# Dependency declarations on the MoE dispatch scatters, and an earlier clearing of the second group's row buffer

A Trainium2 kernel in Tile, reviewed for correctness before it was run.

## The reference

~~~python
import numpy as np
import jax
import jax.numpy as jnp
def _softmax(x, axis=-1):
    return jax.nn.softmax(x, axis=axis)
def _gelu(x):
    return jax.nn.gelu(x, approximate=True)
def _silu(x):
    return jax.nn.silu(x)
def _sigmoid(x):
    return jax.nn.sigmoid(x)
def _layernorm(x, axis=-1, eps=1e-05):
    m = jnp.mean(x, axis=axis, keepdims=True)
    v = jnp.var(x, axis=axis, keepdims=True)
    return (x - m) / jnp.sqrt(v + eps)
def _scatter_add(tgt, idx, src, axis=0):
    return tgt.at[idx].add(src)
def _segment_sum(src, seg, n):
    return jax.ops.segment_sum(src, seg, n)
kernel_name = 'mk_seq_preln_d1_jaxref_r4_e22d92'
def setup_inputs(seed: int=0):
    np.random.seed(seed)
    _w = jnp.asarray
    def _L0_attn_setup():
        import jax, jax.numpy as jnp
        import numpy as np
        NUM_HEADS = 16
        EMBED_DIM = 256
        def _linear_attention(x, Wq, bq, Wk, bk, Wv, bv, Wo, bo):
            B, S, D = x.shape
            H = NUM_HEADS
            hd = D // H
            v = (x @ Wv + bv).reshape(B, S, H, hd)
            q = (x @ Wq + bq).reshape(B, S, H, hd)
            k = (x @ Wk + bk).reshape(B, S, H, hd)
            q = jax.nn.elu(q) + 1.0
            k = jax.nn.elu(k) + 1.0
            qT = q.transpose(1, 0, 2, 3)
            kT = k.transpose(1, 0, 2, 3)
            vT = v.transpose(1, 0, 2, 3)
            s0 = jnp.zeros((B, H, hd, hd), dtype=x.dtype)
            z0 = jnp.zeros((B, H, hd), dtype=x.dtype)
            def step(carry, qkv):
                s, z = carry
                q_i, k_i, v_i = qkv
                s = s + jnp.einsum('bhd,bhm->bhdm', k_i, v_i)
                z = z + k_i
                qs = jnp.einsum('bhd,bhdm->bhm', q_i, s)
                qz = jnp.einsum('bhd,bhd->bh', q_i, z)[..., None]
                return ((s, z), qs / (qz + 1e-06))
            (_, _), values = jax.lax.scan(step, (s0, z0), (qT, kT, vT))
            values = values.transpose(1, 0, 2, 3).reshape(B, S, D)
            return values @ Wo + bo
        key = jax.random.key(seed)
        ks = jax.random.split(key, 6)
        B, S, D = (4, 512, EMBED_DIM)
        sc = 1.0 / np.sqrt(D)
        return {'x': jax.random.normal(ks[0], (B, S, D), dtype=jnp.float32), 'mask': jnp.ones((B, S), dtype=jnp.int32), 'Wq': jax.random.normal(ks[1], (D, D), dtype=jnp.float32) * sc, 'bq': jnp.zeros((D,), dtype=jnp.float32), 'Wk': jax.random.normal(ks[2], (D, D), dtype=jnp.float32) * sc, 'bk': jnp.zeros((D,), dtype=jnp.float32), 'Wv': jax.random.normal(ks[3], (D, D), dtype=jnp.float32) * sc, 'bv': jnp.zeros((D,), dtype=jnp.float32), 'Wo': jax.random.normal(ks[4], (D, D), dtype=jnp.float32) * sc, 'bo': jnp.zeros((D,), dtype=jnp.float32)}
    _L0_attn_in = _L0_attn_setup()
    def _L0_ffn_setup():
        import jax, jax.numpy as jnp
        import numpy as np
        S, B, H, F, E, K = (512, 2, 256, 512, 8, 2)
        def _moe_forward(hidden_states, router_w, w1, b1, w2, b2):
            s, b, h = hidden_states.shape
            T = s * b
            x = hidden_states.reshape(T, h)
            logits = jnp.einsum('th,eh->te', x, router_w)
            topk_logits, topk_idx = jax.lax.top_k(logits, K)
            probs = jax.nn.softmax(topk_logits, axis=-1)
            combine = jnp.zeros((T, E), dtype=x.dtype)
            combine = combine.at[jnp.arange(T)[:, None], topk_idx].add(probs.astype(x.dtype))
            hmid = jnp.einsum('th,efh->etf', x, w1) + b1[:, None, :]
            hmid = jax.nn.gelu(hmid, approximate=False)
            y = jnp.einsum('etf,ehf->eth', hmid, w2) + b2[:, None, :]
            out = jnp.einsum('eth,te->th', y, combine)
            return out.reshape(s, b, h)
        key = jax.random.key(seed)
        ks = jax.random.split(key, 6)
        std = 0.02
        return {'hidden_states': jax.random.normal(ks[0], (S, B, H), dtype=jnp.float32), 'router_w': jax.random.normal(ks[1], (E, H), dtype=jnp.float32) * std, 'w1': jax.random.normal(ks[2], (E, F, H), dtype=jnp.float32) * (1.0 / np.sqrt(H)), 'b1': jnp.zeros((E, F), dtype=jnp.float32), 'w2': jax.random.normal(ks[3], (E, H, F), dtype=jnp.float32) * (1.0 / np.sqrt(F)), 'b2': jnp.zeros((E, H), dtype=jnp.float32)}
    _L0_ffn_in = _L0_ffn_setup()
    _d = {'L0_attn_x': _L0_attn_in['x'], 'L0_attn_mask': _L0_attn_in['mask'], 'L0_attn_Wq': _L0_attn_in['Wq'], 'L0_attn_bq': _L0_attn_in['bq'], 'L0_attn_Wk': _L0_attn_in['Wk'], 'L0_attn_bk': _L0_attn_in['bk'], 'L0_attn_Wv': _L0_attn_in['Wv'], 'L0_attn_bv': _L0_attn_in['bv'], 'L0_attn_Wo': _L0_attn_in['Wo'], 'L0_attn_bo': _L0_attn_in['bo'], 'L0_ffn_router_w': _L0_ffn_in['router_w'], 'L0_ffn_w1': _L0_ffn_in['w1'], 'L0_ffn_b1': _L0_ffn_in['b1'], 'L0_ffn_w2': _L0_ffn_in['w2'], 'L0_ffn_b2': _L0_ffn_in['b2']}
    _x0 = _d['L0_attn_x']
    _d['L0_attn_x'] = jax.random.normal(jax.random.fold_in(jax.random.key(seed), 1), (4, 2048, 256), dtype=_x0.dtype)
    del _x0
    return _d
def reference(L0_attn_x, L0_attn_mask, L0_attn_Wq, L0_attn_bq, L0_attn_Wk, L0_attn_bk, L0_attn_Wv, L0_attn_bv, L0_attn_Wo, L0_attn_bo, L0_ffn_router_w, L0_ffn_w1, L0_ffn_b1, L0_ffn_w2, L0_ffn_b2):
    def _L0_attn_ref(x, mask, Wq, bq, Wk, bk, Wv, bv, Wo, bo):
        import jax, jax.numpy as jnp
        import numpy as np
        NUM_HEADS = 16
        EMBED_DIM = 256
        def _linear_attention(x, Wq, bq, Wk, bk, Wv, bv, Wo, bo):
            B, S, D = x.shape
            H = NUM_HEADS
            hd = D // H
            v = (x @ Wv + bv).reshape(B, S, H, hd)
            q = (x @ Wq + bq).reshape(B, S, H, hd)
            k = (x @ Wk + bk).reshape(B, S, H, hd)
            q = jax.nn.elu(q) + 1.0
            k = jax.nn.elu(k) + 1.0
            qT = q.transpose(1, 0, 2, 3)
            kT = k.transpose(1, 0, 2, 3)
            vT = v.transpose(1, 0, 2, 3)
            s0 = jnp.zeros((B, H, hd, hd), dtype=x.dtype)
            z0 = jnp.zeros((B, H, hd), dtype=x.dtype)
            def step(carry, qkv):
                s, z = carry
                q_i, k_i, v_i = qkv
                s = s + jnp.einsum('bhd,bhm->bhdm', k_i, v_i)
                z = z + k_i
                qs = jnp.einsum('bhd,bhdm->bhm', q_i, s)
                qz = jnp.einsum('bhd,bhd->bh', q_i, z)[..., None]
                return ((s, z), qs / (qz + 1e-06))
            (_, _), values = jax.lax.scan(step, (s0, z0), (qT, kT, vT))
            values = values.transpose(1, 0, 2, 3).reshape(B, S, D)
            return values @ Wo + bo
        return _linear_attention(x, Wq, bq, Wk, bk, Wv, bv, Wo, bo)
    def _L0_ffn_ref(hidden_states, router_w, w1, b1, w2, b2):
        import jax, jax.numpy as jnp
        import numpy as np
        S, B, H, F, E, K = (512, 2, 256, 512, 8, 2)
        def _moe_forward(hidden_states, router_w, w1, b1, w2, b2):
            s, b, h = hidden_states.shape
            T = s * b
            x = hidden_states.reshape(T, h)
            logits = jnp.einsum('th,eh->te', x, router_w)
            topk_logits, topk_idx = jax.lax.top_k(logits, K)
            probs = jax.nn.softmax(topk_logits, axis=-1)
            combine = jnp.zeros((T, E), dtype=x.dtype)
            combine = combine.at[jnp.arange(T)[:, None], topk_idx].add(probs.astype(x.dtype))
            hmid = jnp.einsum('th,efh->etf', x, w1) + b1[:, None, :]
            hmid = jax.nn.gelu(hmid, approximate=False)
            y = jnp.einsum('etf,ehf->eth', hmid, w2) + b2[:, None, :]
            out = jnp.einsum('eth,te->th', y, combine)
            return out.reshape(s, b, h)
        return _moe_forward(hidden_states, router_w, w1, b1, w2, b2)
    x = L0_attn_x
    x = x + _L0_attn_ref(_layernorm(x, axis=-1), L0_attn_mask, L0_attn_Wq, L0_attn_bq, L0_attn_Wk, L0_attn_bk, L0_attn_Wv, L0_attn_bv, L0_attn_Wo, L0_attn_bo)
    x = x + _L0_ffn_ref(_layernorm(x, axis=-1), L0_ffn_router_w, L0_ffn_w1, L0_ffn_b1, L0_ffn_w2, L0_ffn_b2)
    return x
_drawn_inputs = setup_inputs
def setup_inputs(seed=0):
    import zlib
    import numpy as np
    out = dict(_drawn_inputs(seed))
    spreads = {'L0_attn_bq': (0.0, 1.462),
     'L0_attn_bk': (0.0, 2.0),
     'L0_attn_bv': (0.0, 0.1),
     'L0_attn_bo': (0.0, 0.1),
     'L0_ffn_b1': (0.0, 0.1),
     'L0_ffn_b2': (0.0, 0.1)}
    factors = {}
    for name, (base, spread) in spreads.items():
        noise = np.random.default_rng([zlib.crc32(name.encode()), seed]).standard_normal(out[name].shape)
        drawn = base * np.exp(spread * noise) if base else spread * noise
        out[name] = jnp.asarray(drawn.astype(out[name].dtype))
    for name, factor in factors.items():
        out[name] = (out[name] * factor).astype(out[name].dtype)
    return out
~~~

## The kernel before

This version passed the check below.

~~~python
from contextlib import ExitStack
import concourse.bass as bass
import concourse.tile as tile
from concourse import mybir
from concourse.bass import ds, ts
from concourse.masks import make_identity, make_upper_triangular
from concourse._compat import with_exitstack
F32 = mybir.dt.float32
I32 = mybir.dt.int32
U32 = mybir.dt.uint32
AF = mybir.ActivationFunctionType
ALU = mybir.AluOpType
AX = mybir.AxisListType
P = 128
HEADS = 16
HD = 16
VW = HD + 1
LN_EPS = 1e-5
DEN_EPS = 1e-6
@with_exitstack
def kernel_body(
    ctx: ExitStack,
    tc: tile.TileContext,
    x: bass.AP,
    wq: bass.AP,
    wk: bass.AP,
    wv: bass.AP,
    wo: bass.AP,
    bq: bass.AP,
    bk: bass.AP,
    bv: bass.AP,
    bo: bass.AP,
    rw: bass.AP,
    w1: bass.AP,
    b1: bass.AP,
    w2: bass.AP,
    b2: bass.AP,
    out: bass.AP,
):
    nc = tc.nc
    B, S, D = x.shape
    E, _, F = w1.shape
    TB = 512
    NT = TB // P
    NCC = D // P
    NFC = F // P
    NB = S // TB
    NG = 4
    HH = HEADS // 2
    const = ctx.enter_context(tc.tile_pool(name="const", bufs=1))
    wpool = ctx.enter_context(tc.tile_pool(name="weights", bufs=1))
    keep = ctx.enter_context(tc.tile_pool(name="keep", bufs=1))
    grp = ctx.enter_context(tc.tile_pool(name="grp", bufs=2))
    moe = ctx.enter_context(tc.tile_pool(name="moe", bufs=2))
    dram = ctx.enter_context(tc.tile_pool(name="dram", bufs=1, space=bass.MemoryType.DRAM))
    one = ctx.enter_context(tc.tile_pool(name="one", bufs=1))
    two = ctx.enter_context(tc.tile_pool(name="two", bufs=2))
    small = ctx.enter_context(tc.tile_pool(name="small", bufs=3))
    ps_a = ctx.enter_context(tc.tile_pool(name="ps_a", bufs=4, space=bass.MemoryType.PSUM))
    ps_h = ctx.enter_context(tc.tile_pool(name="ps_h", bufs=2, space=bass.MemoryType.PSUM))
    ps_y = ctx.enter_context(tc.tile_pool(name="ps_y", bufs=2, space=bass.MemoryType.PSUM))
    ST = 256
    GROUPS = ((0, 8), (8, 16))
    GROUP_TILES = [(hi - lo) * NT for lo, hi in GROUPS]
    SLOT_TILES = [(2 * n * P + E * (ST - 1)) // ST for n in GROUP_TILES]
    group_of = {n: g for g, (lo, hi) in enumerate(GROUPS) for n in range(lo, hi)}
    blocks = [(b, i * TB) for b in range(B) for i in range(NB)]
    def load_x(n: int):
        b, s0 = blocks[n]
        xt = two.tile([P, NT, D], F32, tag="x", name=f"x_{n}")
        nc.scalar.dma_start(xt, x[b, s0 : s0 + TB, :].rearrange("(t p) d -> p t d", p=P))
        return xt
    xs = {0: load_x(0)}
    def load_square(w, name):
        t = wpool.tile([P, NCC, D], F32, tag=name, name=name)
        nc.sync.dma_start(t, w.rearrange("(cc p) o -> p cc o", p=P))
        return t
    wq_sb = load_square(wq, "wq_sb")
    wk_sb = load_square(wk, "wk_sb")
    wv_sb = load_square(wv, "wv_sb")
    wo_sb = load_square(wo, "wo_sb")
    bq_sb = const.tile([P, NCC], F32, tag="bq", name="bq_sb")
    nc.scalar.dma_start(bq_sb, bq)
    bk_sb = const.tile([P, NCC], F32, tag="bk", name="bk_sb")
    nc.scalar.dma_start(bk_sb, bk)
    bv_bc = const.tile([P, D], F32, tag="bv", name="bv_bc")
    nc.scalar.dma_start(bv_bc, bv.partition_broadcast(P))
    bo_bc = const.tile([P, D], F32, tag="bo", name="bo_bc")
    nc.scalar.dma_start(bo_bc, bo.partition_broadcast(P))
    rw_sb = const.tile([P, NCC, E], F32, tag="rw", name="rw_sb")
    nc.scalar.dma_start(rw_sb, rw.rearrange("(cc p) e -> p cc e", p=P))
    b1_sb = const.tile([P, E * NFC], F32, tag="b1", name="b1_sb")
    nc.scalar.dma_start(b1_sb, b1)
    ident = const.tile([P, P], F32, tag="ident", name="ident")
    make_identity(nc, ident)
    causal = const.tile([P, P], F32, tag="causal", name="causal")
    make_upper_triangular(nc, causal)
    own = const.tile([P, HH, VW], F32, tag="own", name="own")
    nc.gpsimd.memset(own, 1.0)
    nc.gpsimd.affine_select(
        out=own, in_=own, compare_op=ALU.is_ge, fill=0.0, base=0,
        pattern=[[-HD, HH], [0, VW]], channel_multiplier=1,
    )
    nc.gpsimd.affine_select(
        out=own, in_=own, compare_op=ALU.is_ge, fill=0.0, base=HD - 1,
        pattern=[[HD, HH], [0, VW]], channel_multiplier=-1,
    )
    parity = const.tile([P, 2], F32, tag="parity", name="parity")
    for par in range(2):
        nc.vector.tensor_reduce(parity[:, par : par + 1], own[:, par::2, 0], AX.X, ALU.add)
    prio = const.tile([P, E], F32, tag="prio", name="prio")
    for e in range(E):
        nc.vector.memset(prio[:, e : e + 1], float(E - e))
    ones = const.tile([P, P], F32, tag="ones", name="ones")
    nc.vector.memset(ones, 1.0)
    before = const.tile([P, P], F32, tag="before", name="before")
    nc.vector.tensor_tensor(before, causal, ident, ALU.subtract)
    NK = max(max(SLOT_TILES), max(GROUP_TILES) * P // ST) + 1
    count = const.tile([P, NK], F32, tag="count", name="count")
    nc.gpsimd.iota(
        count, pattern=[[1, NK]], base=0, channel_multiplier=0,
        allow_small_or_imprecise_dtypes=True,
    )
    eps_sb = const.tile([P, 1], F32, tag="eps", name="eps_sb")
    nc.vector.memset(eps_sb, LN_EPS)
    v1 = const.tile([P, NT, HEADS, VW], F32, tag="v1", name="v1")
    nc.vector.memset(v1, 1.0)
    state = const.tile([P, NCC, HH, VW], F32, tag="state", name="state")
    def transposed(src, dst):
        for cc in range(NCC):
            pt = ps_a.tile([P, NT, P], F32, tag="ps", name="pt")
            for t in range(NT):
                nc.tensor.transpose(pt[:, t, :], src[:, t, ts(cc, P)], ident)
            nc.scalar.copy(dst[:, cc, :], pt.rearrange("p t i -> p (t i)"))
    def layernorm(src, dst):
        st = small.tile([P, NT, 6], F32, tag="st", name="st")
        mv = small.tile([P, NT, 2], F32, tag="mv", name="mv")
        for t in range(NT):
            nc.vector.bn_stats(st[:, t, :], src[:, t, :])
            nc.vector.bn_aggr(mv[:, t, :], st[:, t, :])
        rstd = small.tile([P, NT], F32, tag="rstd", name="rstd")
        nc.scalar.activation(rstd, mv[:, :, 1], AF.Sqrt, bias=eps_sb)
        nc.vector.reciprocal(rstd, rstd)
        for t in range(NT):
            nc.vector.tensor_scalar(
                dst[:, t, :], src[:, t, :], mv[:, t, 0:1], rstd[:, t : t + 1],
                ALU.subtract, ALU.mult,
            )
    def elu1(ps, bias, dst):
        ex = two.tile([P, TB], F32, tag="ex", name="ex")
        nc.vector.tensor_scalar(ex, ps, bias, 0.0, ALU.add, ALU.min)
        re = two.tile([P, TB], F32, tag="re", name="re")
        nc.scalar.activation(re, ps, AF.Relu, bias=bias)
        nc.scalar.activation(ex, ex, AF.Exp)
        nc.vector.tensor_tensor(dst, ex, re, ALU.add)
    kept = {}
    x1s = [
        dram.tile([P, NT, D], F32, tag=f"x1d{n}", name=f"x1d_{n}") for n in range(len(blocks))
    ]
    chosen = {}
    def attention(n: int):
        b, s0 = blocks[n]
        xt = xs.pop(n)
        xn = one.tile([P, NT, D], F32, tag="xn", name=f"xn_{n}")
        layernorm(xt, xn)
        xb = xt
        nc.gpsimd.tensor_tensor(
            xb, xt, bo_bc.unsqueeze(1).to_broadcast([P, NT, D]), ALU.add
        )
        yield
        xnT = one.tile([P, NCC, TB], F32, tag="xnT", name=f"xnT_{n}")
        transposed(xn, xnT)
        if n + 1 < len(blocks):
            xs[n + 1] = load_x(n + 1)
        yield
        qT = one.tile([P, NCC, TB], F32, tag="qT", name=f"qT_{n}")
        kT = one.tile([P, NCC, TB], F32, tag="kT", name=f"kT_{n}")
        for w, bias, dst in ((wk_sb, bk_sb, kT), (wq_sb, bq_sb, qT)):
            for m in range(NCC):
                pp = ps_a.tile([P, TB], F32, tag="ps", name="pp")
                for cc in range(NCC):
                    nc.tensor.matmul(
                        pp, w[:, cc, ts(m, P)], xnT[:, cc, :],
                        start=(cc == 0), stop=(cc == NCC - 1),
                    )
                elu1(pp, bias[:, m : m + 1], dst[:, m, :])
        qM = one.tile([P, NCC, 2, TB], F32, tag="qM", name=f"qM_{n}")
        for m in range(NCC):
            for par in range(2):
                nc.vector.tensor_scalar_mul(
                    qM[:, m, par, :], qT[:, m, :], parity[:, par : par + 1]
                )
        yield
        for t2 in range(NT // 2):
            pv = ps_a.tile([P, 2, D], F32, tag="ps", name="pv")
            for j in range(2):
                for cc in range(NCC):
                    nc.tensor.matmul(
                        pv[:, j, :], xnT[:, cc, ts(2 * t2 + j, P)], wv_sb[:, cc, :],
                        start=(cc == 0), stop=(cc == NCC - 1),
                    )
            for j in range(2):
                nc.vector.tensor_tensor(
                    v1[:, 2 * t2 + j, :, 0:HD],
                    pv[:, j, :].rearrange("p (h d) -> p h d", d=HD),
                    bv_bc.rearrange("p (h d) -> p h d", d=HD),
                    ALU.add,
                )
        k_tok = one.tile([P, NT, D], F32, tag="k_tok", name=f"k_tok_{n}")
        for t2 in range(NT // 2):
            pk = ps_a.tile([P, 2, D], F32, tag="ps", name="pk")
            for j in range(2):
                for m in range(NCC):
                    nc.tensor.transpose(
                        pk[:, j, ts(m, P)], kT[:, m, ts(2 * t2 + j, P)], ident
                    )
            nc.scalar.copy(k_tok[:, 2 * t2 : 2 * t2 + 2, :], pk)
        if s0 == 0:
            nc.vector.memset(state, 0.0)
        yield
        vals = one.tile([P, NT, D], F32, tag="vals", name=f"vals_{n}")
        for c in range(NT):
            at = two.tile([P, NG, NCC, 2, P], F32, tag="at", name="at")
            scores = [
                ps_a.tile([P, NCC, 2, P], F32, tag="ps", name=f"sc_{g}") for g in range(NG)
            ]
            for m in range(NCC):
                for g in range(NG):
                    rows = slice(32 * g, 32 * g + 32)
                    nc.tensor.matmul(
                        scores[g][:, m, :, :], kT[rows, m, ts(c, P)],
                        qM[rows, m, :, ts(c, P)], start=True, stop=True,
                    )
            for g in range(NG):
                nc.vector.tensor_tensor(
                    at[:, g].rearrange("p m r i -> p (m r) i"),
                    scores[g].rearrange("p m r i -> p (m r) i"),
                    causal.unsqueeze(1).to_broadcast([P, NCC * 2, P]),
                    ALU.mult,
                )
            yield
            po = ps_a.tile([P, HEADS, VW], F32, tag="ps", name="po")
            for m in range(NCC):
                nc.tensor.matmul(
                    po[:, m * HH : (m + 1) * HH, :], qT[:, m, ts(c, P)], state[:, m],
                    start=True, stop=False, skip_group_check=True,
                )
                for k in range(HH):
                    nc.tensor.matmul(
                        po[:, m * HH + k, :], at[:, k // 2, m, k % 2, :],
                        v1[:, c, m * HH + k, :],
                        start=False, stop=(k == HH - 1), skip_group_check=True,
                    )
            pu = ps_a.tile([P, NCC, HH, VW], F32, tag="ps", name="pu")
            for m in range(NCC):
                nc.tensor.matmul(
                    pu[:, m], k_tok[:, c, ts(m, P)], v1[:, c, m * HH : (m + 1) * HH, :],
                    start=True, stop=True,
                )
            du = two.tile([P, NCC, HH * VW], F32, tag="du", name="du")
            nc.vector.tensor_tensor(
                du,
                pu.rearrange("p m h w -> p m (h w)"),
                own.rearrange("p h w -> p (h w)").unsqueeze(1).to_broadcast([P, NCC, HH * VW]),
                ALU.mult,
            )
            state_f = state.rearrange("p m h w -> p m (h w)")
            nc.vector.tensor_tensor(state_f, state_f, du, ALU.add)
            rden = small.tile([P, HEADS], F32, tag="rden", name="rden")
            nc.vector.tensor_scalar_add(rden, po[:, :, HD], DEN_EPS)
            nc.vector.reciprocal(rden, rden)
            nc.vector.tensor_tensor(
                vals[:, c, :].rearrange("p (h d) -> p h d", d=HD),
                po[:, :, 0:HD],
                rden.unsqueeze(2).to_broadcast([P, HEADS, HD]),
                ALU.mult,
            )
            yield
        valsT = one.tile([P, NCC, TB], F32, tag="xnT", name=f"valsT_{n}")
        transposed(vals, valsT)
        acc = keep.tile([P, NT, D], F32, tag="x1", bufs=2, name=f"x1_{n}")
        for t2 in range(NT // 2):
            px = ps_a.tile([P, 2, D], F32, tag="ps", name="px")
            for j in range(2):
                for cc in range(NCC):
                    nc.tensor.matmul(
                        px[:, j, :], valsT[:, cc, ts(2 * t2 + j, P)], wo_sb[:, cc, :],
                        start=(cc == 0), stop=(cc == NCC - 1),
                    )
            pair = slice(2 * t2, 2 * t2 + 2)
            nc.vector.tensor_tensor(acc[:, pair, :], px, xb[:, pair, :], ALU.add)
        yield
        xn2 = keep.tile([P, NT, D], F32, tag="xn2", bufs=8, name=f"xn2_{n}")
        layernorm(acc, xn2)
        yield
        xn2T = one.tile([P, NCC, TB], F32, tag="xn2T", name=f"xn2T_{n}")
        transposed(xn2, xn2T)
        router(n, xn2T)
        nc.sync.dma_start(x1s[n], acc)
        kept[n] = xn2
        yield
    def router(n: int, xn2T):
        g = group_of[n]
        lo = GROUPS[g][0]
        if n == lo:
            chosen[g] = (
                grp.tile([P, GROUP_TILES[g], 2, E], F32, tag="sel", name=f"sel_{g}"),
                grp.tile([P, GROUP_TILES[g], 2], F32, tag="wt", name=f"wt_{g}"),
            )
        tiles = slice((n - lo) * NT, (n - lo + 1) * NT)
        pl = ps_a.tile([P, NT, E], F32, tag="ps", name="pl")
        for t in range(NT):
            for cc in range(NCC):
                nc.tensor.matmul(
                    pl[:, t, :], xn2T[:, cc, ts(t, P)], rw_sb[:, cc, :],
                    start=(cc == 0), stop=(cc == NCC - 1),
                )
        lg = small.tile([P, NT, E], F32, tag="lg", name="lg")
        nc.vector.tensor_copy(lg, pl)
        def wide(v):
            return v.unsqueeze(2).to_broadcast([P, NT, E])
        prio_b = prio.unsqueeze(1).to_broadcast([P, NT, E])
        tops = []
        for r in range(2):
            top = small.tile([P, NT], F32, tag=f"top{r}", name="top")
            nc.vector.tensor_reduce(top, lg, AX.X, ALU.max)
            eq = small.tile([P, NT, E], F32, tag=f"eq{r}", name="eq")
            nc.vector.tensor_tensor(eq, lg, wide(top), ALU.is_equal)
            nc.vector.tensor_tensor(eq, eq, prio_b, ALU.mult)
            first = small.tile([P, NT], F32, tag=f"first{r}", name="first")
            nc.vector.tensor_reduce(first, eq, AX.X, ALU.max)
            sel = chosen[g][0][:, tiles, r, :]
            nc.vector.tensor_tensor(sel, eq, wide(first), ALU.is_equal)
            if r == 0:
                nc.vector.scalar_tensor_tensor(lg, sel, -3.0e38, lg, ALU.mult, ALU.add)
            tops.append(top)
        ed = small.tile([P, NT], F32, tag="ed", name="ed")
        nc.vector.tensor_tensor(ed, tops[1], tops[0], ALU.subtract)
        nc.scalar.activation(ed, ed, AF.Exp)
        p1 = chosen[g][1][:, tiles, 0]
        den = small.tile([P, NT], F32, tag="den", name="den")
        nc.vector.tensor_scalar_add(den, ed, 1.0)
        nc.vector.reciprocal(p1, den)
        nc.vector.tensor_tensor(chosen[g][1][:, tiles, 1], ed, p1, ALU.mult)
    placed = {}
    def place(g: int):
        lo, hi = GROUPS[g]
        T, K = GROUP_TILES[g], SLOT_TILES[g]
        sel, wt = chosen[g]
        sel_f = sel.rearrange("p t k e -> p (t k e)")
        M = 2 * T
        rank = grp.tile([P, M, E], F32, tag="rank", bufs=1, name=f"rank_{g}")
        total = grp.tile([P, E, M], F32, tag="total", bufs=1, name=f"total_{g}")
        for c in range(0, M * E, 512):
            w = min(512, M * E - c)
            pr = ps_a.tile([P, w], F32, tag="ps", name="pr")
            nc.tensor.matmul(pr, before, sel_f[:, c : c + w], start=True, stop=True)
            nc.vector.tensor_copy(rank.rearrange("p m e -> p (m e)")[:, c : c + w], pr)
            pt = ps_a.tile([P, w], F32, tag="ps", name="ptot")
            nc.tensor.matmul(pt, ones, sel_f[:, c : c + w], start=True, stop=True)
            nc.vector.tensor_copy(
                total[:, :, c // E : (c + w) // E].rearrange("p e m -> p m e"),
                pt.rearrange("p (m e) -> p m e", e=E),
            )
        total_f = total.rearrange("p e m -> p (e m)")
        run = grp.tile([P, E, M], F32, tag="run", bufs=1, name=f"run_{g}")
        run_f = run.rearrange("p e m -> p (e m)")
        nc.vector.tensor_tensor_scan(run_f, total_f, total_f, 0.0, ALU.add, ALU.bypass)
        ends = small.tile([P, E + 1], F32, tag="ends", name="ends")
        nc.vector.memset(ends[:, 0:1], 0.0)
        nc.vector.tensor_copy(ends[:, 1 : E + 1], run[:, :, M - 1])
        num = small.tile([P, E], F32, tag="num", name="num")
        nc.vector.tensor_tensor(num, ends[:, 1 : E + 1], ends[:, 0:E], ALU.subtract)
        J = T * P // ST
        steps = small.tile([P, J], F32, tag="steps", name="steps")
        nc.vector.tensor_scalar_mul(steps, count[:, 0:J], float(ST))
        more = grp.tile([P, E, J], F32, tag="more", bufs=1, name="more")
        nc.vector.tensor_tensor(
            more, num.unsqueeze(2).to_broadcast([P, E, J]),
            steps.unsqueeze(1).to_broadcast([P, E, J]), ALU.is_gt,
        )
        nt = small.tile([P, E], F32, tag="nt", name="nt")
        nc.vector.tensor_reduce(nt, more, AX.X, ALU.add)
        upto = small.tile([P, E], F32, tag="upto", name="upto")
        nc.vector.tensor_tensor_scan(upto, nt, nt, 0.0, ALU.add, ALU.bypass)
        shift = small.tile([P, E], F32, tag="shift", name="shift")
        nc.vector.tensor_tensor(shift, upto, nt, ALU.subtract)
        nc.vector.scalar_tensor_tensor(
            shift, shift, float(ST), ends[:, 0:E], ALU.mult, ALU.subtract
        )
        nc.vector.tensor_tensor(run_f, run_f, total_f, ALU.subtract)
        nc.vector.tensor_tensor(
            run, run, shift.unsqueeze(2).to_broadcast([P, E, M]), ALU.add
        )
        nc.vector.tensor_tensor(rank, rank, run.rearrange("p e m -> p m e"), ALU.add)
        nc.vector.tensor_tensor(rank, rank, sel.rearrange("p t k e -> p (t k) e"), ALU.mult)
        slot_f = grp.tile([P, M], F32, tag="slot_f", bufs=1, name=f"slot_f_{g}")
        nc.vector.tensor_reduce(slot_f, rank, AX.X, ALU.add)
        slot = grp.tile([P, M], U32, tag="slot", name=f"slot_{g}")
        nc.vector.tensor_copy(slot, slot_f)
        own_e = grp.tile([P, K, E], F32, tag="own_e", bufs=1, name="own_e")
        nc.vector.tensor_tensor(
            own_e, upto.unsqueeze(1).to_broadcast([P, K, E]),
            count[:, 0:K].unsqueeze(2).to_broadcast([P, K, E]), ALU.is_le,
        )
        te_f = small.tile([P, K], F32, tag="te_f", name="te_f")
        nc.vector.tensor_reduce(te_f, own_e, AX.X, ALU.add)
        nc.vector.tensor_scalar_min(te_f, te_f, float(E - 1))
        te = grp.tile([P, K], I32, tag="te", name=f"te_{g}")
        nc.vector.tensor_copy(te, te_f)
        nc.vector.tensor_tensor(
            own_e, te_f.unsqueeze(2).to_broadcast([P, K, E]),
            count[:, 0:E].unsqueeze(1).to_broadcast([P, K, E]), ALU.is_equal,
        )
        b1t = grp.tile([P, K, NFC], F32, tag="b1t", name=f"b1t_{g}")
        b1_v = b1_sb.rearrange("p (e f) -> p f e", f=NFC)
        for f in range(NFC):
            prod = grp.tile([P, K, E], F32, tag="prod", bufs=1, name="prod")
            nc.vector.tensor_tensor(
                prod, own_e, b1_v[:, f, :].unsqueeze(1).to_broadcast([P, K, E]), ALU.mult
            )
            nc.vector.tensor_reduce(b1t[:, :, f], prod, AX.X, ALU.add)
        yield
        for n in range(lo, hi):
            xn2 = kept[n]
            for t in range(NT):
                for k in range(2):
                    m = ((n - lo) * NT + t) * 2 + k
                    nc.gpsimd.indirect_dma_start(
                        out=rows[g][:, :],
                        out_offset=bass.IndirectOffsetOnAxis(ap=slot[:, m : m + 1], axis=0),
                        in_=xn2[:, t, :], in_offset=None,
                    )
        placed[g] = (slot, te, b1t, wt)
    rows = [dram.tile([k * ST, D], F32, tag=f"rows{g}", name=f"rows_{g}") for g, k in enumerate(SLOT_TILES)]
    ys = [dram.tile([k * ST, D], F32, tag=f"ys{g}", name=f"ys_{g}") for g, k in enumerate(SLOT_TILES)]
    zero = const.tile([P, ST // P * D], F32, tag="zero", name="zero")
    nc.vector.memset(zero, 0.0)
    def clear(g: int):
        for k in range(SLOT_TILES[g]):
            nc.sync.dma_start(
                rows[g][ts(k, ST), :].rearrange("(a p) d -> p a d", p=P),
                zero.rearrange("p (a d) -> p a d", d=D),
            )
    NS = ST // P
    def experts(g: int):
        slot, te, b1t, wt = placed[g]
        K = SLOT_TILES[g]
        def fetch(k):
            e = nc.sync.value_load(te[0:1, k : k + 1], min_val=0, max_val=E - 1)
            xs_t = moe.tile([P, NS, D], F32, tag="xs", bufs=3, name=f"xs_{g}_{k}")
            nc.sync.dma_start(xs_t, rows[g][ts(k, ST), :].rearrange("(a p) d -> p a d", p=P))
            w1t = moe.tile([P, NCC, F], F32, tag="w1", bufs=2, name=f"w1_{g}_{k}")
            nc.sync.dma_start(
                w1t, w1[ds(e, 1), :, :].rearrange("o (cc p) f -> p (o cc) f", p=P)
            )
            w2t = moe.tile([P, NFC, D], F32, tag="w2", bufs=2, name=f"w2_{g}_{k}")
            nc.sync.dma_start(
                w2t, w2[ds(e, 1), :, :].rearrange("o (fc p) d -> p (o fc) d", p=P)
            )
            b2t = moe.tile([P, D], F32, tag="b2", bufs=2, name=f"b2_{g}_{k}")
            nc.sync.dma_start(b2t, b2[ds(e, 1), :].to_broadcast([P, D]))
            return xs_t, w1t, w2t, b2t
        def turned(k, xs_t):
            xT = moe.tile([P, NCC, ST], F32, tag="xT", name=f"xT_{g}_{k}")
            pt = ps_h.tile([P, NCC, NS, P], F32, tag="ph", name="pt")
            for cc in range(NCC):
                for a in range(NS):
                    nc.tensor.transpose(pt[:, cc, a, :], xs_t[:, a, ts(cc, P)], ident)
            nc.vector.tensor_copy(
                xT.rearrange("p c s -> p (c s)"), pt.rearrange("p c a s -> p (c a s)")
            )
            return xT
        def hidden(k, xT, w1t):
            hT = moe.tile([P, NFC, ST], F32, tag="hT", name=f"hT_{g}_{k}")
            for f2 in range(NFC // 2):
                ph = ps_h.tile([P, 2, ST], F32, tag="ph", name="ph")
                for j in range(2):
                    f = 2 * f2 + j
                    for cc in range(NCC):
                        nc.tensor.matmul(
                            ph[:, j, :], w1t[:, cc, ts(f, P)], xT[:, cc, :],
                            start=(cc == 0), stop=(cc == NCC - 1),
                        )
                for j in range(2):
                    f = 2 * f2 + j
                    nc.scalar.activation(
                        hT[:, f, :], ph[:, j, :], AF.Gelu, bias=b1t[:, k, f : f + 1]
                    )
            return hT
        def output(k, hT, w2t, b2t):
            py = ps_y.tile([P, NS, D], F32, tag="py", name="py")
            for a in range(NS):
                for f in range(NFC):
                    nc.tensor.matmul(
                        py[:, a, :], hT[:, f, ts(a, P)], w2t[:, f, :],
                        start=(f == 0), stop=(f == NFC - 1),
                    )
            yt = moe.tile([P, NS, D], F32, tag="y", bufs=2, name=f"y_{g}_{k}")
            nc.vector.tensor_tensor(
                yt, py, b2t.unsqueeze(1).to_broadcast([P, NS, D]), ALU.add
            )
            nc.sync.dma_start(ys[g][ts(k, ST), :].rearrange("(a p) d -> p a d", p=P), yt)
        got = {k: fetch(k) for k in range(2)}
        xT = turned(0, got[0][0])
        last = None
        for k in range(K):
            if k + 2 < K:
                got[k + 2] = fetch(k + 2)
            xs_t, w1t, w2t, b2t = got.pop(k)
            hT = hidden(k, xT, w1t)
            if k + 1 < K:
                xT = turned(k + 1, got[k + 1][0])
            yield
            if last is not None:
                output(*last)
            last = (k, hT, w2t, b2t)
            yield
        output(*last)
    def combine(g: int):
        lo, hi = GROUPS[g]
        slot, te, b1t, wt = placed[g]
        for n in range(lo, hi):
            b, s0 = blocks[n]
            x1 = moe.tile([P, NT, D], F32, tag="x1l", name=f"x1l_{n}")
            nc.sync.dma_start(x1, x1s[n])
            for t in range(NT):
                i = (n - lo) * NT + t
                got = moe.tile([P, 2, D], F32, tag="got", bufs=4, name=f"got_{n}_{t}")
                for k in range(2):
                    m = 2 * i + k
                    nc.gpsimd.indirect_dma_start(
                        out=got[:, k, :], out_offset=None, in_=ys[g][:, :],
                        in_offset=bass.IndirectOffsetOnAxis(ap=slot[:, m : m + 1], axis=0),
                    )
                for k in range(2):
                    nc.vector.scalar_tensor_tensor(
                        x1[:, t, :], got[:, k, :], wt[:, i, k : k + 1], x1[:, t, :],
                        ALU.mult, ALU.add,
                    )
            nc.sync.dma_start(
                out[b, s0 : s0 + TB, :].rearrange("(t p) d -> p t d", p=P), x1
            )
            yield
    def run_all(it):
        for _ in it:
            pass
    clear(0)
    for n in range(*GROUPS[0]):
        run_all(attention(n))
    run_all(place(0))
    clear(1)
    first = GROUPS[1][0]
    for n in range(first, first + 2):
        run_all(attention(n))
    work = experts(0)
    for n in range(first + 2, GROUPS[1][1]):
        for i, _ in enumerate(attention(n)):
            if i % 2:
                next(work, None)
    run_all(place(1))
    run_all(work)
    done = combine(0)
    for i, _ in enumerate(experts(1)):
        if i % 8 == 7:
            next(done, None)
    run_all(done)
    run_all(combine(1))
_OUTS = [((4, 2048, 256), 'float32')]
def kernel(**inputs):
    import numpy as _np
    import concourse.bacc as _bacc
    import concourse.tile as _tile
    from concourse import mybir as _mybir
    from concourse.bass_utils import run_bass_kernel_spmd as _run
    g = {k: _np.asarray(v) for k, v in inputs.items()}
    host = {
        'x': g['L0_attn_x'],
        'wq': g['L0_attn_Wq'],
        'wk': g['L0_attn_Wk'],
        'wv': g['L0_attn_Wv'],
        'wo': g['L0_attn_Wo'],
        'bq': g['L0_attn_bq'].reshape(-1, 128).T,
        'bk': g['L0_attn_bk'].reshape(-1, 128).T,
        'bv': g['L0_attn_bv'],
        'bo': g['L0_attn_bo'],
        'rw': g['L0_ffn_router_w'].T,
        'w1': g['L0_ffn_w1'].transpose(0, 2, 1),
        'b1': g['L0_ffn_b1'].reshape(-1, 128).T,
        'w2': g['L0_ffn_w2'].transpose(0, 2, 1),
        'b2': g['L0_ffn_b2'],
    }
    nc = _bacc.Bacc("TRN2", target_bir_lowering=False, num_devices=1)
    arrays, args = {}, []
    for name, a in host.items():
        a = _np.ascontiguousarray(a)
        arrays[f"in_{name}_dram"] = a
        args.append(nc.dram_tensor(f"in_{name}_dram", a.shape, _mybir.dt.from_np(a.dtype), kind="ExternalInput").ap())
    for i, (shape, dtype) in enumerate(_OUTS):
        dt = _mybir.dt.from_np(_np.dtype(dtype))
        args.append(nc.dram_tensor(f"out_{i}_dram", shape, dt, kind="ExternalOutput").ap())
    with _tile.TileContext(nc) as tc:
        kernel_body(tc, *args)
    r = _run(nc, [arrays], core_ids=[0])
    got = tuple(r.results[0][f"out_{i}_dram"] for i in range(len(_OUTS)))
    return got[0]
~~~

## The change

The dispatch writes each token's normalised row into an expert-sorted DRAM buffer with 64 indirect DMAs per group. Every one of them names the whole of `rows[g]` as its output, so the scheduler chains them one after another. The change declares the scatters of a group independent of each other, because every (token, choice) pair has its own slot, so that they can be in flight together. It also moves `clear(1)` to the start, so that the zero fill of the second buffer is finished long before that buffer is needed.

~~~diff
--- before.py
+++ after.py
@@ -425,13 +425,16 @@
             xn2 = kept[n]
             for t in range(NT):
                 for k in range(2):
                     m = ((n - lo) * NT + t) * 2 + k
-                    nc.gpsimd.indirect_dma_start(
+                    sc = nc.gpsimd.indirect_dma_start(
                         out=rows[g][:, :],
                         out_offset=bass.IndirectOffsetOnAxis(ap=slot[:, m : m + 1], axis=0),
                         in_=xn2[:, t, :], in_offset=None,
                     )
+                    sc = getattr(sc, "ins", sc)
+                    tc.declare_no_dep(sc, group=f"rows{g}", reason="distinct rows")
+                    tc.add_to_no_dep_group(f"rows{g}", sc)
         placed[g] = (slot, te, b1t, wt)
     rows = [dram.tile([k * ST, D], F32, tag=f"rows{g}", name=f"rows_{g}") for g, k in enumerate(SLOT_TILES)]
     ys = [dram.tile([k * ST, D], F32, tag=f"ys{g}", name=f"ys_{g}") for g, k in enumerate(SLOT_TILES)]
     zero = const.tile([P, ST // P * D], F32, tag="zero", name="zero")
@@ -545,12 +548,12 @@
     def run_all(it):
         for _ in it:
             pass
     clear(0)
+    clear(1)
     for n in range(*GROUPS[0]):
         run_all(attention(n))
     run_all(place(0))
-    clear(1)
     first = GROUPS[1][0]
     for n in range(first, first + 2):
         run_all(attention(n))
     work = experts(0)
~~~

## The check

The check is the build for the chip, then a run in the instruction-level simulator with its race detector on. The run must end, and the outputs must be finite and agree with the reference within bounds. The ways it can end:

A. it passes
B. a data race: two accesses to the same memory (SBUF, PSUM or DRAM) that nothing orders, a PSUM bank conflict among them
C. a semaphore race: a wait that different increments can meet, or an increment or clear that is not ordered with a wait and can change what the wait sees
D. deadlock or hang: instructions wait on each other for ever, whether the build finds the cycle, the simulator stops, or the run times out
E. NaN or inf turns up in an output or on the way
F. wrong values: finite, but they differ from the reference by more than the check allows
G. a read of memory that was never written or still holds another tile's data, or an access out of bounds
H. the build refuses the kernel: no space, an operand or instruction that the hardware rules do not allow, or a check of the builder such as low-precision accumulation
I. the chip stops the program with an error

## The review, before the run

**Distinct rows.** The declaration is sound only if no two scatters of a group hit the same row.
- `before` is `causal` minus `ident`, so the first matmul counts strictly earlier partitions of the same tile and choice.
- The scan over `(e m)` minus `total_f` gives the exclusive prefix. `shift` subtracts the expert's start and adds `ST` times the slot tiles of earlier experts.
- `sel` is one-hot per (token, choice), and the two choices have different `m`. The sum is therefore a unique position inside the expert's own padded range.
- With T = 32, `SLOT_TILES` = (8192 + 8·255)//256 = 39, which is also the largest possible sum of ceilings. J = 16 steps of 256 cover the 4096 tokens that one expert can receive at most.
- All values stay below 9984, so they are exact in fp32. The declared reason holds, within one DMA and between DMAs.

**Clear before scatter.** `clear(g)` writes 39 blocks of `rows[g]` from the sync queue. These DMAs are not in group `rows{g}`, so the first scatter keeps its write-after-write edge to them.
- If the access history drops the clears once a full-range scatter is recorded, later scatters lose a direct edge. They still issue on gpsimd after the first one, provided that order is kept.
- All 64 share `slot`, and their `xn2` tiles are ready by then. No scatter has a reason to be scheduled ahead of the first.

**Scatter before fetch.** `fetch` reads `rows[g][ts(k, ST), :]` and must wait for all 64 scatters. Formerly, waiting for the last one was enough because the chain carried the rest.
- Now the framework must keep every group member as a writer of the tile. If it kept only the latest, the fetch would wait on one DMA lane of eight, and scatters issued after that one could still be landing. The Trainium skill's DMA page says that DMAs on one queue give no completion order.
- The change names only scatters as group members. The fetch is outside the group, so nothing in the code waives its edges. This is the place that deserves the least trust.

**Scatter against scatter in the race detector.** The accesses are declared as `rows[g][:, :]`. Actual addresses are disjoint. A detector that took the whole range for an indirect write and ignored the declaration would report a race.

**Semaphores.** Up to 64 scatters per group now share eight software DMA lanes, where the chain used to allow one at a time.
- The passing version already puts the four square weight loads and 39 unordered `clear` DMAs on the hardware lanes, so reuse of a lane is managed there. The software lanes should follow the same rule.
- Group 1's scatters cannot overlap group 0's scatters: `xn2` has `bufs=8`, so the eight `xn2` tiles of group 1 wait for the scatters that read the eight of group 0.

**Moved `clear(1)`.** `rows`, `ys` and `zero` exist before the call. `rows_1` has its own tag and no earlier user, and no reader comes before `experts(1)`. There is no slot cycle. Only early sync traffic grows.

**Padding rows.** The fetch reads whole 256-row tiles. All 39 are zeroed, so there is no unwritten read. Slot tiles past the last used one are computed, but `combine` never gathers them.

**Source buffers.** The read of `xn2[:, t, :]` and of `slot` by each scatter is still tracked. `grp` holds two `slot` tiles for two groups.

**Names and API.** `rows` inside `attention` is a local slice and does not shadow the list used in `place`. `getattr(sc, "ins", sc)` takes either a wrapper or a bare instruction. The arguments of the two calls look specific rather than guessed.

**Numerics.** No arithmetic changed.

The remaining doubt is how the declaration treats the reader's edges and whether the detector resolves indirect addresses. An interface for naming disjoint writes is useful only if later readers still wait for every writer.

Chances: A 0.60, B 0.27, C 0.03, D 0.02, E 0.005, F 0.02, G 0.005, H 0.04, I 0.01.

Forecast: A

## The result

The version passed the check.

## An earlier try

An earlier version of this change produced NaN or inf:

~~~text
NonfiniteError: rows_0_165 has 64768 nan elements, 98.828125%
~~~

From that version to this one:

~~~diff
--- before.py
+++ after.py
@@ -426,11 +426,14 @@
             for t in range(NT):
                 for k in range(2):
                     m = ((n - lo) * NT + t) * 2 + k
-                    nc.gpsimd.indirect_dma_start(
+                    sc = nc.gpsimd.indirect_dma_start(
                         out=rows[g][:, :],
                         out_offset=bass.IndirectOffsetOnAxis(ap=slot[:, m : m + 1], axis=0),
                         in_=xn2[:, t, :], in_offset=None,
                     )
+                    sc = getattr(sc, "ins", sc)
+                    tc.declare_no_dep(sc, group=f"rows{g}", reason="distinct rows")
+                    tc.add_to_no_dep_group(f"rows{g}", sc)
         placed[g] = (slot, te, b1t, wt)
     rows = [dram.tile([k * ST, D], F32, tag=f"rows{g}", name=f"rows_{g}") for g, k in enumerate(SLOT_TILES)]
     ys = [dram.tile([k * ST, D], F32, tag=f"ys{g}", name=f"ys_{g}") for g, k in enumerate(SLOT_TILES)]
@@ -545,6 +548,8 @@
     def run_all(it):
         for _ in it:
             pass
+    clear(0)
+    clear(1)
     for n in range(*GROUPS[0]):
         run_all(attention(n))
     run_all(place(0))
~~~

## Which parts matter

Each of these was run through the same check:

- the change without its part at lines 434 to 434 (from `placed[g] = (slot, te, b1t, wt)`) of the kernel before: passed the check
- the change without its part at lines 549 to 549 (from `for n in range(*GROUPS[0]):`) of the kernel before: produced NaN or inf ("NonfiniteError: rows_1_166 has 41216 nan elements, 62.890625%")

## Why

The change does two separate things, and the runs settle them unequally.

**The zero fill is necessary, and its new place is enough.** `fetch` reads a whole slot tile, `rows[g][ts(k, ST), :]`, which is 256 rows of 256 floats or 65536 elements. An expert's last slot tile is usually only partly filled by the scatters.
- The earlier try called `clear` nowhere. It stopped with `rows_0_165 has 64768 nan elements, 98.828125%`. Since 64768 / 256 = 253, this is a tile with 3 written rows and 253 unwritten ones.
- The change without the inserted `clear(1)` still deletes the old call, so group 1 is never cleared. It stopped with `rows_1_166 has 41216 nan elements, 62.890625%`: 161 unwritten rows of 256.
- In the full change, both `clear` calls come before any attention block. `for k in range(SLOT_TILES[g])` covers every tile that `experts` fetches, because `K = SLOT_TILES[g]` there too. `combine` never gathers a padding row, so its value matters only in being written and finite.

**Moving the clear earlier is legal.** `rows`, `ys` and `zero` are all created above the call. `rows_1` has its own tag, and nothing else touches it before `place(1)`. In code order the zero fill still precedes the scatters. A `clear(g)` placed between the scatters of `place(g)` and the fetches of `experts(g)` would overwrite the tokens with zeros and give wrong values (not run).

**The scatters are really disjoint.** `rank` counts earlier partitions. The scan minus `total_f` adds earlier tiles and choices. `shift` moves each expert to its own multiple of 256. The 8192 assignments of a group fill at most (8192 + 8·255) // 256 = 39 tiles, which is the allocation, and all indices are below 9984 and so exact in fp32. If two pairs shared a slot, the waived edges could leave a real conflict unordered (not run).

**Only the scatters are in the group.** Both calls name `sc` and nothing else. The clears and the fetches are not declared, so their edges to the scatters stay as the framework makes them. Declaring either in `rows{g}` could waive the order of zero fill before scatter, or of scatter before read (not run).

**The declaration is not what makes it pass.** The change without the three inserted lines also passed. Then the scatters of a group keep their order; with the lines they may overlap. Both give accepted values, and the race detector reported nothing in either.

**Not settled.** No run shows how many waits a fetch carries, nor whether the framework keeps all 64 scatters of a group as writers. Correct values are weak evidence here. The clears come before all attention work in the code, so a lost edge from clear to scatter could be hidden by time alone. The detector's silence is stronger, but no run shows whether it also skips pairs that are declared free of dependence. No timing was shown, so the gain from overlapping is unknown as well.

## On a chip

The Trainium skill's page "DMA: Bandwidth & Descriptors" says that nothing orders DMAs across the 16 engines and that only the full completion count shows the data has landed; the pass does not show that each `fetch` waits for that count from every one of the 64 scatters of its group. Nothing shown measures the overlapped scatters on a chip.

## The review in hindsight

The forecast was right. The step that best matches the runs is "The fetch reads whole 256-row tiles. All 39 are zeroed, so there is no unwritten read." The two failing variants failed exactly where that stops being true. The review gave it one short paragraph. It placed the least trust on the reader's edges, which no run separates.

The slot arithmetic under "Distinct rows" was worked out fully and supports the declared reason. The argument that "The fetch is outside the group, so nothing in the code waives its edges" reads the code correctly. It remains an inference about how the framework tracks several writers, and the review said so.

One step is weaker than it sounds: "No scatter has a reason to be scheduled ahead of the first." That is a guess about the scheduler, not a line of code. Once the scatters are declared independent, nothing printed fixes their order. The firmer ground was that the clears are not in the group, so the declaration itself does not waive a scatter's order after them; whether every scatter keeps its own edge to the clears is not shown.

## What to carry to other kernels

When a zero fill is moved or dropped, compare the rows that the reader fetches with the rows that the scatters write: a reader of whole padded tiles needs the fill even if the padding is never used later. Both runs that lacked a clear stopped on unwritten rows. When writes are declared free of dependence, prove from the index arithmetic that they are disjoint, check that the fills and the readers stay outside the declaration, and check that each reader still waits for the completion of every one of those writes.
